# Packing the pair products into four tiles with staged SBUF moves, and running the MLP one chunk behind the Gram products

A Trainium2 kernel in raw Bass, reviewed for correctness before it was run.

## The reference

~~~python
import numpy as np
import jax
import jax.numpy as jnp
def _softmax(x, axis=-1):
    return jax.nn.softmax(x, axis=axis)
def _gelu(x):
    return jax.nn.gelu(x, approximate=True)
def _silu(x):
    return jax.nn.silu(x)
def _sigmoid(x):
    return jax.nn.sigmoid(x)
def _layernorm(x, axis=-1, eps=1e-05):
    m = jnp.mean(x, axis=axis, keepdims=True)
    v = jnp.var(x, axis=axis, keepdims=True)
    return (x - m) / jnp.sqrt(v + eps)
def _scatter_add(tgt, idx, src, axis=0):
    return tgt.at[idx].add(src)
def _segment_sum(src, seg, n):
    return jax.ops.segment_sum(src, seg, n)
kernel_name = 'mk_dlrm_tower_d1_rec_r8_636a32'
def setup_inputs(seed: int=0):
    np.random.seed(seed)
    _w = jnp.asarray
    def _rec_inputs():
        import jax
        import jax.numpy as jnp
        _tk = jax.random.key(seed)
        dense_ctx = jax.random.normal(jax.random.fold_in(_tk, 190), (512, 16), jnp.float32)
        ids = jnp.stack([jax.random.randint(jax.random.fold_in(_tk, 200 + f), (512,), 0, v, jnp.int32) for f, v in enumerate([1250, 12500, 125000, 1000, 1000, 1250, 1250, 1000, 1000, 1250, 1250, 12500, 1000, 1000, 12500, 12500, 1000, 1250, 1250, 1000, 1000, 1250, 12500, 1250, 12500, 1250, 1000])], axis=1)
        tbl_0 = 0.05 * jax.random.normal(jax.random.fold_in(_tk, 500 + 0), (1250, 128), jnp.float32)
        tbl_1 = 0.05 * jax.random.normal(jax.random.fold_in(_tk, 500 + 1), (12500, 128), jnp.float32)
        tbl_2 = 0.05 * jax.random.normal(jax.random.fold_in(_tk, 500 + 2), (125000, 128), jnp.float32)
        tbl_3 = 0.05 * jax.random.normal(jax.random.fold_in(_tk, 500 + 3), (1000, 128), jnp.float32)
        tbl_4 = 0.05 * jax.random.normal(jax.random.fold_in(_tk, 500 + 4), (1000, 128), jnp.float32)
        tbl_5 = 0.05 * jax.random.normal(jax.random.fold_in(_tk, 500 + 5), (1250, 128), jnp.float32)
        tbl_6 = 0.05 * jax.random.normal(jax.random.fold_in(_tk, 500 + 6), (1250, 128), jnp.float32)
        tbl_7 = 0.05 * jax.random.normal(jax.random.fold_in(_tk, 500 + 7), (1000, 128), jnp.float32)
        tbl_8 = 0.05 * jax.random.normal(jax.random.fold_in(_tk, 500 + 8), (1000, 128), jnp.float32)
        tbl_9 = 0.05 * jax.random.normal(jax.random.fold_in(_tk, 500 + 9), (1250, 128), jnp.float32)
        tbl_10 = 0.05 * jax.random.normal(jax.random.fold_in(_tk, 500 + 10), (1250, 128), jnp.float32)
        tbl_11 = 0.05 * jax.random.normal(jax.random.fold_in(_tk, 500 + 11), (12500, 128), jnp.float32)
        tbl_12 = 0.05 * jax.random.normal(jax.random.fold_in(_tk, 500 + 12), (1000, 128), jnp.float32)
        tbl_13 = 0.05 * jax.random.normal(jax.random.fold_in(_tk, 500 + 13), (1000, 128), jnp.float32)
        tbl_14 = 0.05 * jax.random.normal(jax.random.fold_in(_tk, 500 + 14), (12500, 128), jnp.float32)
        tbl_15 = 0.05 * jax.random.normal(jax.random.fold_in(_tk, 500 + 15), (12500, 128), jnp.float32)
        tbl_16 = 0.05 * jax.random.normal(jax.random.fold_in(_tk, 500 + 16), (1000, 128), jnp.float32)
        tbl_17 = 0.05 * jax.random.normal(jax.random.fold_in(_tk, 500 + 17), (1250, 128), jnp.float32)
        tbl_18 = 0.05 * jax.random.normal(jax.random.fold_in(_tk, 500 + 18), (1250, 128), jnp.float32)
        tbl_19 = 0.05 * jax.random.normal(jax.random.fold_in(_tk, 500 + 19), (1000, 128), jnp.float32)
        tbl_20 = 0.05 * jax.random.normal(jax.random.fold_in(_tk, 500 + 20), (1000, 128), jnp.float32)
        tbl_21 = 0.05 * jax.random.normal(jax.random.fold_in(_tk, 500 + 21), (1250, 128), jnp.float32)
        tbl_22 = 0.05 * jax.random.normal(jax.random.fold_in(_tk, 500 + 22), (12500, 128), jnp.float32)
        tbl_23 = 0.05 * jax.random.normal(jax.random.fold_in(_tk, 500 + 23), (1250, 128), jnp.float32)
        tbl_24 = 0.05 * jax.random.normal(jax.random.fold_in(_tk, 500 + 24), (12500, 128), jnp.float32)
        tbl_25 = 0.05 * jax.random.normal(jax.random.fold_in(_tk, 500 + 25), (1250, 128), jnp.float32)
        tbl_26 = 0.05 * jax.random.normal(jax.random.fold_in(_tk, 500 + 26), (1000, 128), jnp.float32)
        _rk = jax.random.fold_in(_tk, 7)
        W_top1 = 0.0521996 * jax.random.normal(jax.random.fold_in(_tk, 801), (367, 512), jnp.float32)
        W_top2 = 0.0441942 * jax.random.normal(jax.random.fold_in(_tk, 802), (512, 256), jnp.float32)
        W_top3 = 0.0625 * jax.random.normal(jax.random.fold_in(_tk, 803), (256, 1), jnp.float32)
        b_top1 = jnp.zeros((512,), jnp.float32)
        b_top2 = jnp.zeros((256,), jnp.float32)
        return (dense_ctx, ids, tbl_0, tbl_1, tbl_2, tbl_3, tbl_4, tbl_5, tbl_6, tbl_7, tbl_8, tbl_9, tbl_10, tbl_11, tbl_12, tbl_13, tbl_14, tbl_15, tbl_16, tbl_17, tbl_18, tbl_19, tbl_20, tbl_21, tbl_22, tbl_23, tbl_24, tbl_25, tbl_26, W_top1, b_top1, W_top2, b_top2, W_top3)
    dense_ctx, ids, tbl_0, tbl_1, tbl_2, tbl_3, tbl_4, tbl_5, tbl_6, tbl_7, tbl_8, tbl_9, tbl_10, tbl_11, tbl_12, tbl_13, tbl_14, tbl_15, tbl_16, tbl_17, tbl_18, tbl_19, tbl_20, tbl_21, tbl_22, tbl_23, tbl_24, tbl_25, tbl_26, W_top1, b_top1, W_top2, b_top2, W_top3 = _rec_inputs()
    def _L0_rec_setup():
        import jax, jax.numpy as jnp
        import numpy as np
        NUM_FEATURES = 27
        EMBED_DIM = 128
        BATCH = 4096
        key = jax.random.key(seed)
        inputs = jax.random.normal(key, (BATCH, NUM_FEATURES, EMBED_DIM), dtype=jnp.float32)
        return {'inputs': inputs}
    _L0_rec_all = _L0_rec_setup()
    _L0_rec_in = {k: v for k, v in _L0_rec_all.items() if k in ()}
    del _L0_rec_all
    return {'dense_ctx': dense_ctx, 'ids': ids, 'tbl_0': tbl_0, 'tbl_1': tbl_1, 'tbl_2': tbl_2, 'tbl_3': tbl_3, 'tbl_4': tbl_4, 'tbl_5': tbl_5, 'tbl_6': tbl_6, 'tbl_7': tbl_7, 'tbl_8': tbl_8, 'tbl_9': tbl_9, 'tbl_10': tbl_10, 'tbl_11': tbl_11, 'tbl_12': tbl_12, 'tbl_13': tbl_13, 'tbl_14': tbl_14, 'tbl_15': tbl_15, 'tbl_16': tbl_16, 'tbl_17': tbl_17, 'tbl_18': tbl_18, 'tbl_19': tbl_19, 'tbl_20': tbl_20, 'tbl_21': tbl_21, 'tbl_22': tbl_22, 'tbl_23': tbl_23, 'tbl_24': tbl_24, 'tbl_25': tbl_25, 'tbl_26': tbl_26, 'W_top1': W_top1, 'b_top1': b_top1, 'W_top2': W_top2, 'b_top2': b_top2, 'W_top3': W_top3}
def reference(dense_ctx, ids, tbl_0, tbl_1, tbl_2, tbl_3, tbl_4, tbl_5, tbl_6, tbl_7, tbl_8, tbl_9, tbl_10, tbl_11, tbl_12, tbl_13, tbl_14, tbl_15, tbl_16, tbl_17, tbl_18, tbl_19, tbl_20, tbl_21, tbl_22, tbl_23, tbl_24, tbl_25, tbl_26, W_top1, b_top1, W_top2, b_top2, W_top3):
    import jax
    import jax.numpy as jnp
    def _L0_rec_ref(inputs):
        import jax, jax.numpy as jnp
        import numpy as np
        NUM_FEATURES = 27
        EMBED_DIM = 128
        BATCH = 4096
        interactions = jnp.einsum('bnd,bmd->bnm', inputs, inputs)
        n = inputs.shape[1]
        i, j = jnp.triu_indices(n, k=1)
        return interactions[:, i, j]
    e = jnp.stack([tbl_0[ids[:, 0]], tbl_1[ids[:, 1]], tbl_2[ids[:, 2]], tbl_3[ids[:, 3]], tbl_4[ids[:, 4]], tbl_5[ids[:, 5]], tbl_6[ids[:, 6]], tbl_7[ids[:, 7]], tbl_8[ids[:, 8]], tbl_9[ids[:, 9]], tbl_10[ids[:, 10]], tbl_11[ids[:, 11]], tbl_12[ids[:, 12]], tbl_13[ids[:, 13]], tbl_14[ids[:, 14]], tbl_15[ids[:, 15]], tbl_16[ids[:, 16]], tbl_17[ids[:, 17]], tbl_18[ids[:, 18]], tbl_19[ids[:, 19]], tbl_20[ids[:, 20]], tbl_21[ids[:, 21]], tbl_22[ids[:, 22]], tbl_23[ids[:, 23]], tbl_24[ids[:, 24]], tbl_25[ids[:, 25]], tbl_26[ids[:, 26]]], axis=1)
    z = _L0_rec_ref(e)
    z = z.reshape(z.shape[0], -1)
    h = jnp.concatenate([z, dense_ctx], axis=1)
    h = jnp.maximum(h @ W_top1 + b_top1, 0.0)
    h = jnp.maximum(h @ W_top2 + b_top2, 0.0)
    y = h @ W_top3
    return y
_drawn_inputs = setup_inputs
def setup_inputs(seed=0):
    import zlib
    import numpy as np
    out = dict(_drawn_inputs(seed))
    spreads = {'b_top1': (0.0, 0.1), 'b_top2': (0.0, 0.1)}
    factors = {}
    for name, (base, spread) in spreads.items():
        noise = np.random.default_rng([zlib.crc32(name.encode()), seed]).standard_normal(out[name].shape)
        drawn = base * np.exp(spread * noise) if base else spread * noise
        out[name] = jnp.asarray(drawn.astype(out[name].dtype))
    for name, factor in factors.items():
        out[name] = (out[name] * factor).astype(out[name].dtype)
    return out
~~~

## The kernel before

This version passed the check below.

~~~python
from contextlib import ExitStack
import concourse.bass as bass
from concourse import mybir
F32 = mybir.dt.float32
F32R = mybir.dt.float32r
I32 = mybir.dt.int32
U32 = mybir.dt.uint32
ALU = mybir.AluOpType
ACT = mybir.ActivationFunctionType
P = 128
QUAD = 32
QUADS = P // QUAD
BANK = 512
TGROUP = 4
PICK_ROWS = 8
ROWBUFS = 3
WARMUP = 12
H1_ORDER = (2, 3, 0, 1)
PICKED = (3, 4, 7, 8, 12, 13, 16, 19)
def pair_place(lower, upper):
    return (upper - 1) % QUADS, lower, (upper - 1) // QUADS
def slot_order(features):
    return list(PICKED) + [t for t in range(features) if t not in PICKED]
def dlrm_tower(nc, ids, ids_picked, dense, picked, gathered, w1, b1, w2, b2, w3, out):
    K = len(picked)
    F = K + len(gathered)
    CHUNKS = ids.shape[1]
    DROWS, B = dense.shape[1:]
    D = gathered[0].shape[1]
    TILES, H1 = w1.shape[1:]
    H2 = w2.shape[2]
    OB1, OB2 = H1 // P, H2 // P
    PR = picked[0].shape[0] // PICK_ROWS
    BLOCKS = P // QUADS
    REGION = 2 * (BANK // P)
    REGIONS = BLOCKS // REGION
    assert D == P and B == CHUNKS * P == BANK and F <= QUAD - DROWS and OB1 == 4 and OB2 == 2
    assert TILES == pair_place(0, F - 1)[2] + 1 and CHUNKS == ROWBUFS + 1
    GROUPS = [(a, min(a + TGROUP, F)) for a in range(K, F, TGROUP)]
    NG = len(GROUPS)
    LASTK = PICK_ROWS - 1
    HALFK = PICK_ROWS // 2
    assert K >= TILES and K >= NG and NG % 2 == 1
    with ExitStack() as ctx:
        def sb(name, shape, dt=F32):
            return ctx.enter_context(nc.sbuf_tensor(name, shape, dt))
        def ps(name, shape):
            return ctx.enter_context(nc.psum_tensor(name, shape, F32))
        def sem(name):
            return ctx.enter_context(nc.semaphore(name))
        idx = sb("idx", [P, CHUNKS, F - K], I32)
        rows = sb("rows", [P, ROWBUFS, F - K, D])
        embT = sb("embT", [P, CHUNKS, BLOCKS, QUADS, QUAD])
        pairs = sb("pairs", [P, TILES, B])
        ident = sb("ident", [P, P])
        w1_sb = sb("w1_sb", [P, TILES, H1])
        w2_sb = sb("w2_sb", [P, OB1, H2])
        w3_sb = sb("w3_sb", [P, OB2])
        b1_sb = sb("b1_sb", [P, OB1])
        b2_sb = sb("b2_sb", [P, OB2])
        zero = sb("zero", [P, 1])
        h1 = sb("h1", [P, 2, OB1, P])
        h2 = sb("h2", [P, 2, OB2, P])
        y_sb = sb("y_sb", [1, B])
        rownum = sb("rownum", [PR, PICK_ROWS])
        wanted = sb("wanted", [PR, 2, B], I32)
        table = sb("table", [PR, 2, PICK_ROWS, D])
        high = sb("high", [PR, 2, PICK_ROWS, D], F32R)
        low = sb("low", [PR, 2, PICK_ROWS, D], F32R)
        onehot = sb("onehot", [PR, 2, PICK_ROWS, B], F32R)
        last_negated = sb("last_negated", [PR, 1])
        one = sb("one", [PR, 1])
        off = sb("off", [PR, B])
        tp = [ps(f"tp{i}", [P, TGROUP, P]) for i in range(2)]
        gram = [ps(f"gram{i}", [P, REGION, P]) for i in range(2)]
        acc = [ps(f"acc{i}", [P, BANK]) for i in range(2)]
        s_ids = sem("s_ids")
        s_w1 = sem("s_w1")
        s_small = sem("s_small")
        s_dense = sem("s_dense")
        s_y = sem("s_y")
        s_rownum = sem("s_rownum")
        s_table = [sem(f"s_table{i}") for i in range(2)]
        s_wanted = [sem(f"s_wanted{i}") for i in range(2)]
        s_gath = [[sem(f"s_gath{c}_{q}") for q in range(NG)] for c in range(CHUNKS)]
        s_zeroident = sem("s_zeroident")
        s_zero = sem("s_zero")
        s_ident = sem("s_ident")
        s_padded = sem("s_padded")
        s_cleared = sem("s_cleared")
        s_onehot = sem("s_onehot")
        s_lasthot = sem("s_lasthot")
        s_consts = sem("s_consts")
        s_negated = sem("s_negated")
        s_off = sem("s_off")
        s_high = sem("s_high")
        s_low = sem("s_low")
        s_pick = sem("s_pick")
        s_pickout = sem("s_pickout")
        s_tp = sem("s_tp")
        s_emb = [sem(f"s_emb{i}") for i in range(2)]
        s_gram = sem("s_gram")
        s_pairs = [sem(f"s_pairs_{e}") for e in ("dve", "act")]
        s_h1 = sem("s_h1")
        s_h1out = [sem(f"s_h1out{i}") for i in range(2)]
        s_h2 = sem("s_h2")
        s_h2out = [sem(f"s_h2out{i}") for i in range(2)]
        s_yacc = sem("s_yacc")
        s_yout = sem("s_yout")
        def h1_bank(o):
            return acc[o][:, 0:P] if o < 2 else gram[o - 2][:, 0, :]
        def emb_out(copy, n):
            a, b = GROUPS[n % NG]
            return copy(embT[:, n // NG, :, :, a:b].rearrange("d g s t -> d s g t"),
                        tp[n % 2][:, 0:b - a, :].rearrange("d t (s g) -> d s g t", s=QUADS))
        def pairs_out(copy, c, h, quadrants):
            for s in quadrants:
                b0 = c * P + s * BLOCKS + h * REGION
                for j in range(QUADS):
                    uppers = range(1 + j, F, QUADS)
                    at = s * (F - 1) + j
                    src = gram[h % 2][QUAD * s:QUAD * s + F, :, at:at + QUADS * (len(uppers) - 1) + 1:QUADS]
                    last = copy(pairs[QUAD * j:QUAD * j + F, 0:len(uppers), b0:b0 + REGION],
                                src.rearrange("p g r -> p r g"))
            return last
        def groups_after(c, o):
            if c + 1 == CHUNKS:
                return []
            after = {None: [0, 1], 2: [2], 3: [3], 0: [], 1: range(4, NG)}
            if c == 0:
                after = {None: [2, 3], 2: [], 3: [], 0: [], 1: range(4, NG)}
            return [NG * (c + 1) + q for q in after[o] if q < NG]
        block = ctx.enter_context(nc.Block())
        @block.sync
        def _(sp):
            def load_picked(i):
                if i >= 2:
                    sp.wait_ge(s_onehot, (i - 1) * LASTK)
                    sp.wait_ge(s_lasthot, i - 1)
                sp.dma_start(wanted[:, i % 2, :],
                             ids_picked[i:i + 1, :].to_broadcast([PR, B])).then_inc(s_wanted[i % 2], 16)
                if i >= 2:
                    sp.wait_ge(s_low, i - 1)
                rows_of = picked[i].rearrange("(p k) d -> p k d", k=PICK_ROWS)
                cut = PR // 16 * 16
                for a, b in ((0, cut), (cut, PR)):
                    sp.dma_start(table[a:b, i % 2, :, :], rows_of[a:b]).then_inc(s_table[i % 2], 16)
            sp.dma_start(idx[:, :, :], ids).then_inc(s_ids, 16)
            load_picked(0)
            load_picked(1)
            sp.dma_start(w2_sb[:, :, :], w2).then_inc(s_small, 16)
            sp.dma_start(w3_sb[:, :], w3).then_inc(s_small, 16)
            sp.dma_start(b1_sb[:, :], b1).then_inc(s_small, 16)
            sp.dma_start(b2_sb[:, :], b2).then_inc(s_small, 16)
            for i in range(2, K):
                load_picked(i)
            sp.dma_start(w1_sb[:, :, :], w1).then_inc(s_w1, 16)
            sp.wait_ge(s_cleared, 1)
            for j in range(QUADS):
                top = QUAD * (j + 1)
                sp.dma_start(pairs[top - DROWS:top, 0, :], dense[j]).then_inc(s_dense, 16)
            for c in range(CHUNKS):
                sp.wait_ge(s_yout, c + 1)
                sp.dma_start(out[c], y_sb[0:1, c * P:(c + 1) * P]).then_inc(s_y, 16)
            sp.wait_ge(s_y, 16 * CHUNKS)
        @block.gpsimd
        def _(pool):
            nc.gpsimd.iota(rownum[:, :], base=0, pattern=[[1, PICK_ROWS]], channel_multiplier=PICK_ROWS,
                           allow_small_or_imprecise_dtypes=True).then_inc(s_rownum, 1)
            nc.gpsimd.iota(last_negated[:, :], base=-LASTK, pattern=[[0, 1]], channel_multiplier=-PICK_ROWS,
                           allow_small_or_imprecise_dtypes=True).then_inc(s_negated, 1)
            nc.gpsimd.memset(ident[:, :], 0.0).then_inc(s_zeroident, 1)
            pool.wait_ge(s_zeroident, 1)
            nc.gpsimd.affine_select(out=ident[:, :], in_=ident[:, :], compare_op=ALU.not_equal, fill=1.0,
                                    base=0, pattern=[[-1, P]], channel_multiplier=1).then_inc(s_ident, 1)
            pool.wait_ge(s_ids, 16)
            for c in range(CHUNKS):
                if c == ROWBUFS:
                    pool.wait_ge(s_tp, NG)
                for q, (a, b) in enumerate(GROUPS):
                    for t in range(a - K, b - K):
                        pool.indirect_dma_start(
                            rows[:, c % ROWBUFS, t, :], None, gathered[t],
                            bass.IndirectOffsetOnAxis(ap=idx[:, c, t:t + 1].bitcast(U32), axis=0),
                        ).then_inc(s_gath[c][q], 16)
        @block.tensor
        def _(pe):
            def pick(i):
                pe.wait_ge(s_high, i + 1)
                if i >= 2:
                    pe.wait_ge(s_pickout, i - 1)
                for k in range(HALFK):
                    pe.wait_ge(s_onehot, i * LASTK + k + 1)
                    nc.tensor.matmul(acc[i % 2][:, :], high[:, i % 2, k, :], onehot[:, i % 2, k, :],
                                     start=(k == 0), stop=False)
                pe.wait_ge(s_low, i + 1)
                for k in range(HALFK):
                    nc.tensor.matmul(acc[i % 2][:, :], low[:, i % 2, k, :], onehot[:, i % 2, k, :],
                                     start=False, stop=False)
                for k in (LASTK, *range(HALFK, LASTK)):
                    if k == LASTK:
                        pe.wait_ge(s_lasthot, i + 1)
                    else:
                        pe.wait_ge(s_onehot, i * LASTK + k + 1)
                    for part in (high, low):
                        last = nc.tensor.matmul(acc[i % 2][:, :], part[:, i % 2, k, :], onehot[:, i % 2, k, :],
                                                start=False, stop=(k == LASTK - 1 and part is low))
                last.then_inc(s_pick, 1)
            def transposes(n):
                c, q = n // NG, n % NG
                a, b = GROUPS[q]
                pe.wait_ge(s_gath[c][q], 16 * (b - a))
                if n >= 2:
                    pe.wait_ge(s_emb[n % 2], n // 2)
                for t in range(a, b):
                    last = nc.tensor.transpose(tp[n % 2][:, t - a, :], rows[:, c % ROWBUFS, t - K, :], ident[:, :])
                last.then_inc(s_tp, 1)
            def gram_region(c, h):
                n = c * REGIONS + h
                if h < 2 and c > 0:
                    pe.wait_ge(s_h1out[h], 2 * c - 1)
                if n >= 2:
                    for e in range(2):
                        pe.wait_ge(s_pairs[e], n - 1)
                for i in range(REGION):
                    four = embT[:, c, h * REGION + i, :, :]
                    last = nc.tensor.matmul(
                        gram[h % 2][:, i, 0:QUADS * (F - 1)].rearrange("p (s n) -> p s n", s=QUADS),
                        four.rearrange("d s n -> d (s n)"), four[:, :, 1:F], start=True, stop=True)
                last.then_inc(s_gram, 1)
            def layer1(c, o):
                for r in range(TILES):
                    last = nc.tensor.matmul(h1_bank(o), w1_sb[:, r, o * P:(o + 1) * P],
                                            pairs[:, r, c * P:(c + 1) * P], start=(r == 0), stop=(r == TILES - 1))
                last.then_inc(s_h1, 1)
            def layer2(c, o):
                if o == 0:
                    pe.wait_ge(s_h1out[0], 2 * c + 2)
                for n, i in enumerate(H1_ORDER):
                    if n % 2 == 1 and o == 0:
                        pe.wait_ge(s_h1out[1], 2 * c + n // 2 + 1)
                    last = nc.tensor.matmul(acc[o][:, 0:P], w2_sb[:, i, o * P:(o + 1) * P],
                                            h1[:, c % 2, i, :], start=(n == 0), stop=(n == OB1 - 1))
                last.then_inc(s_h2, 1)
            def layer3(c):
                for i in range(OB2):
                    pe.wait_ge(s_h2out[i], c + 1)
                    last = nc.tensor.matmul(acc[0][0:1, 0:P], w3_sb[:, i:i + 1], h2[:, c % 2, i, :],
                                            start=(i == 0), stop=(i == OB2 - 1))
                last.then_inc(s_yacc, 1)
            pe.wait_ge(s_ident, 1)
            for _ in range(WARMUP):
                nc.tensor.matmul(acc[1][:, 0:P], ident[:, :], ident[:, :], start=True, stop=True)
            for i in range(K):
                pick(i)
                if i < NG:
                    transposes(i)
            transposes(NG)
            transposes(NG + 1)
            pe.wait_ge(s_padded, 1)
            pe.wait_ge(s_pickout, K)
            for c in range(CHUNKS):
                if c > 0:
                    layer2(c - 1, 0)
                for bank in range(2):
                    pe.wait_ge(s_emb[bank], (NG * (c + 1) + 1 - bank) // 2)
                for h in range(REGIONS):
                    gram_region(c, h)
                for n in groups_after(c, None):
                    transposes(n)
                if c > 0:
                    layer2(c - 1, 1)
                if c == 0:
                    pe.wait_ge(s_w1, 16)
                    pe.wait_ge(s_small, 64)
                    pe.wait_ge(s_dense, 16 * QUADS)
                for e in range(2):
                    pe.wait_ge(s_pairs[e], REGIONS * (c + 1))
                for o in H1_ORDER:
                    if o == 0 and c > 0:
                        pe.wait_ge(s_yout, c)
                    layer1(c, o)
                    for n in groups_after(c, o):
                        transposes(n)
                    if o == 2 and c > 0:
                        layer3(c - 1)
            for o in range(OB2):
                layer2(CHUNKS - 1, o)
            layer3(CHUNKS - 1)
        @block.vector
        def _(dve):
            def transposed(n):
                if n == NG or (n % 2 == 0 and n > NG):
                    dve.wait_ge(s_tp, n + 1)
                    emb_out(nc.vector.tensor_copy, n).then_inc(s_emb[n % 2], 1)
            def h1_block(c, o):
                dve.wait_ge(s_h1, c * OB1 + H1_ORDER.index(o) + 1)
                nc.vector.tensor_scalar(h1[:, c % 2, o, :], h1_bank(o), b1_sb[:, o:o + 1], 0.0,
                                        ALU.add, ALU.max).then_inc(s_h1out[0], 1)
            def h2_block(c):
                dve.wait_ge(s_h2, c * OB2 + 1)
                nc.vector.tensor_scalar(h2[:, c % 2, 0, :], acc[0][:, 0:P], b2_sb[:, 0:1], 0.0,
                                        ALU.add, ALU.max).then_inc(s_h2out[0], 1)
            def y_row(c):
                dve.wait_ge(s_yacc, c + 1)
                nc.vector.tensor_copy(y_sb[0:1, c * P:(c + 1) * P], acc[0][0:1, 0:P]).then_inc(s_yout, 1)
            nc.vector.memset(zero[:, :], 0.0).then_inc(s_zero, 1)
            nc.vector.memset(one[:, :], 1.0).then_inc(s_consts, 1)
            dve.wait_ge(s_rownum, 1)
            for i in range(K):
                dve.wait_ge(s_wanted[i % 2], 16 * (i // 2 + 1))
                if i >= 2:
                    dve.wait_ge(s_pick, i - 1)
                for k in range(LASTK):
                    if k == HALFK:
                        dve.wait_ge(s_high, i + 1)
                        nc.vector.tensor_tensor(low[:, i % 2], table[:, i % 2], high[:, i % 2].bitcast(F32),
                                                ALU.subtract).then_inc(s_low, 1)
                    nc.vector.tensor_scalar(onehot[:, i % 2, k, :], wanted[:, i % 2, :], rownum[:, k:k + 1],
                                            None, ALU.is_equal).then_inc(s_onehot, 1)
            transposed(NG)
            transposed(NG + 1)
            dve.wait_ge(s_cleared, TILES)
            dve.wait_ge(s_small, 64)
            for c in range(CHUNKS):
                if c > 0:
                    h2_block(c - 1)
                for h in range(REGIONS):
                    dve.wait_ge(s_gram, c * REGIONS + h + 1)
                    pairs_out(nc.vector.tensor_copy, c, h, (0, 1)).then_inc(s_pairs[0], 1)
                for n in groups_after(c, None):
                    transposed(n)
                for o in H1_ORDER:
                    if o % 2 == 0:
                        h1_block(c, o)
                    for n in groups_after(c, o):
                        transposed(n)
                    if o == 2 and c > 0:
                        y_row(c - 1)
            h2_block(CHUNKS - 1)
            y_row(CHUNKS - 1)
        @block.scalar
        def _(act):
            def transposed(n):
                if n < NG or (n % 2 == 1 and n > NG):
                    act.wait_ge(s_tp, n + 1)
                    emb_out(nc.scalar.copy, n).then_inc(s_emb[n % 2], 1)
            def h1_block(c, o):
                act.wait_ge(s_h1, c * OB1 + H1_ORDER.index(o) + 1)
                nc.scalar.activation(h1[:, c % 2, o, :], h1_bank(o), ACT.Relu,
                                     bias=b1_sb[:, o:o + 1]).then_inc(s_h1out[1], 1)
            def h2_block(c):
                act.wait_ge(s_h2, c * OB2 + 2)
                nc.scalar.activation(h2[:, c % 2, 1, :], acc[1][:, 0:P], ACT.Relu,
                                     bias=b2_sb[:, 1:2]).then_inc(s_h2out[1], 1)
            def split(i):
                act.wait_ge(s_table[i % 2], 32 * (i // 2 + 1))
                if i >= 2:
                    act.wait_ge(s_pick, i - 1)
                nc.scalar.copy(high[:, i % 2], table[:, i % 2]).then_inc(s_high, 1)
            def last_onehot(i):
                act.wait_ge(s_wanted[i % 2], 16 * (i // 2 + 1))
                if i >= 1:
                    act.wait_ge(s_lasthot, i)
                if i >= 2:
                    act.wait_ge(s_pick, i - 1)
                nc.scalar.activation(off[:, :], wanted[:, i % 2, :], ACT.Abs,
                                     bias=last_negated[:, :]).then_inc(s_off, 1)
                act.wait_ge(s_off, i + 1)
                nc.scalar.activation(onehot[:, i % 2, LASTK, :], off[:, :], ACT.Relu,
                                     bias=one[:, :], scale=-1.0).then_inc(s_lasthot, 1)
            act.wait_ge(s_zero, 1)
            pads = embT[:, :, :, :, F:QUAD].rearrange("d c g s n -> d (c g s) n")
            nc.scalar.copy(pads, zero[:, :].unsqueeze(2).to_broadcast(list(pads.shape))).then_inc(s_padded, 1)
            act.wait_ge(s_negated, 1)
            act.wait_ge(s_consts, 1)
            split(0)
            last_onehot(0)
            split(1)
            last_onehot(1)
            for i in range(K):
                if i < TILES:
                    nc.scalar.copy(pairs[:, i, :], zero[:, :].to_broadcast([P, B])).then_inc(s_cleared, 1)
                act.wait_ge(s_pick, i + 1)
                if i + 2 < K:
                    split(i + 2)
                nc.scalar.copy(embT[:, :, :, :, i].rearrange("d c g s -> d c s g"),
                               acc[i % 2][:, :].rearrange("d (c s g) -> d c s g", c=CHUNKS, s=QUADS),
                               ).then_inc(s_pickout, 1)
                if i + 2 < K:
                    last_onehot(i + 2)
                if i < NG:
                    transposed(i)
            act.wait_ge(s_cleared, TILES)
            act.wait_ge(s_small, 64)
            for c in range(CHUNKS):
                for h in range(REGIONS):
                    act.wait_ge(s_gram, c * REGIONS + h + 1)
                    pairs_out(nc.scalar.copy, c, h, (2, 3)).then_inc(s_pairs[1], 1)
                for n in groups_after(c, None):
                    transposed(n)
                if c > 0:
                    h2_block(c - 1)
                for o in H1_ORDER:
                    if o % 2 == 1:
                        h1_block(c, o)
                    for n in groups_after(c, o):
                        transposed(n)
            h2_block(CHUNKS - 1)
def kernel(**inputs):
    import numpy as np
    import concourse.bacc as bacc
    from concourse.bass_utils import run_bass_kernel_spmd
    ids, dense, w1 = inputs["ids"], inputs["dense_ctx"], inputs["W_top1"]
    B, F = ids.shape
    h1 = w1.shape[1]
    drows = dense.shape[1] // QUADS
    order = slot_order(F)
    slot_of = {t: n for n, t in enumerate(order)}
    tiles = pair_place(0, F - 1)[2] + 1
    placed = np.zeros((QUADS, QUAD, tiles, h1), w1.dtype)
    pair = 0
    for t in range(F):
        for u in range(t + 1, F):
            lower, upper = sorted((slot_of[t], slot_of[u]))
            placed[pair_place(lower, upper)] = w1[pair]
            pair += 1
    placed[:, QUAD - drows:, 0] = w1[pair:].reshape(QUADS, drows, h1)
    K = len(PICKED)
    laid = {
        "ids": ids[:, order[K:]].reshape(B // P, P, F - K).transpose(1, 0, 2),
        "ids_picked": ids[:, order[:K]].T,
        "dense": dense.T.reshape(QUADS, drows, B),
        "w1": placed.reshape(P, tiles, h1),
        "b1": inputs["b_top1"].reshape(-1, P).T,
        "w2": inputs["W_top2"].reshape(h1 // P, P, -1).transpose(1, 0, 2),
        "b2": inputs["b_top2"].reshape(-1, P).T,
        "w3": inputs["W_top3"].reshape(-1, P).T,
    }
    for t in range(F):
        laid[f"tbl_{t}"] = inputs[f"tbl_{t}"]
    nc = bacc.Bacc("TRN2", target_bir_lowering=False, num_devices=1)
    arrays, ap = {}, {}
    for name, a in laid.items():
        a = np.ascontiguousarray(a)
        arrays[f"in_{name}_dram"] = a
        ap[name] = nc.dram_tensor(f"in_{name}_dram", a.shape, mybir.dt.from_np(a.dtype), kind="ExternalInput").ap()
    out = nc.dram_tensor("out_y_dram", (B // P, 1, P), F32, kind="ExternalOutput").ap()
    tables = [ap[f"tbl_{t}"] for t in order]
    dlrm_tower(nc, ap["ids"], ap["ids_picked"], ap["dense"], tables[:K], tables[K:],
               ap["w1"], ap["b1"], ap["w2"], ap["b2"], ap["w3"], out)
    r = run_bass_kernel_spmd(nc, [arrays], core_ids=[0])
    return r.results[0]["out_y_dram"].reshape(B, 1)
~~~

## The change

The change shrinks the first layer's contraction from seven tiles to four. The pairs of the ten lowest upper slots are staged and moved by DMA into unused rows of tiles 0 to 2, and the dense rows go to tile 3. Layers 1 and 2 of a chunk now run after the next chunk's Gram matmuls and layer 3 one chunk later, so the moves and evacuations are hidden. The last chunk starts layer 1 early on the tile that needs no move and finishes its blocks in the order 2, 3, 0, 1. A ninth 1000-row table is picked by one-hot matmul instead of being gathered.

~~~diff
--- before.py
+++ after.py
@@ -14,29 +14,41 @@
 TGROUP = 4
 PICK_ROWS = 8
 ROWBUFS = 3
 WARMUP = 12
-H1_ORDER = (2, 3, 0, 1)
-PICKED = (3, 4, 7, 8, 12, 13, 16, 19)
-def pair_place(lower, upper):
-    return (upper - 1) % QUADS, lower, (upper - 1) // QUADS
+TILES = 4
+PICKED = (3, 4, 7, 8, 12, 13, 16, 19, 20)
+def low_columns(features):
+    return features - 1 - QUADS * TILES
+def pair_place(lower, upper, features):
+    low = low_columns(features)
+    if upper > low:
+        return (upper - low - 1) % QUADS, lower, (upper - low - 1) // QUADS
+    return (upper - 1) // (TILES - 1), moved_row(features) + lower, (upper - 1) % (TILES - 1)
+def moved_row(features):
+    return features - 1 - QUADS
 def slot_order(features):
     return list(PICKED) + [t for t in range(features) if t not in PICKED]
 def dlrm_tower(nc, ids, ids_picked, dense, picked, gathered, w1, b1, w2, b2, w3, out):
     K = len(picked)
     F = K + len(gathered)
     CHUNKS = ids.shape[1]
     DROWS, B = dense.shape[1:]
     D = gathered[0].shape[1]
-    TILES, H1 = w1.shape[1:]
+    H1 = w1.shape[2]
     H2 = w2.shape[2]
     OB1, OB2 = H1 // P, H2 // P
     PR = picked[0].shape[0] // PICK_ROWS
     BLOCKS = P // QUADS
     REGION = 2 * (BANK // P)
     REGIONS = BLOCKS // REGION
     assert D == P and B == CHUNKS * P == BANK and F <= QUAD - DROWS and OB1 == 4 and OB2 == 2
-    assert TILES == pair_place(0, F - 1)[2] + 1 and CHUNKS == ROWBUFS + 1
+    LOW = low_columns(F)
+    MOVED = moved_row(F)
+    PER_QUADRANT = TILES - 1
+    MOVES = -(-LOW // PER_QUADRANT)
+    assert 0 < LOW <= QUADS * PER_QUADRANT and MOVED + LOW <= QUAD and CHUNKS == ROWBUFS + 1
+    assert w1.shape[1] == TILES
     GROUPS = [(a, min(a + TGROUP, F)) for a in range(K, F, TGROUP)]
     NG = len(GROUPS)
     LASTK = PICK_ROWS - 1
     HALFK = PICK_ROWS // 2
@@ -51,8 +63,9 @@
         idx = sb("idx", [P, CHUNKS, F - K], I32)
         rows = sb("rows", [P, ROWBUFS, F - K, D])
         embT = sb("embT", [P, CHUNKS, BLOCKS, QUADS, QUAD])
         pairs = sb("pairs", [P, TILES, B])
+        stage = sb("stage", [LOW, 2, LOW, P])
         ident = sb("ident", [P, P])
         w1_sb = sb("w1_sb", [P, TILES, H1])
         w2_sb = sb("w2_sb", [P, OB1, H2])
         w3_sb = sb("w3_sb", [P, OB2])
@@ -100,8 +113,9 @@
         s_tp = sem("s_tp")
         s_emb = [sem(f"s_emb{i}") for i in range(2)]
         s_gram = sem("s_gram")
         s_pairs = [sem(f"s_pairs_{e}") for e in ("dve", "act")]
+        s_moved = [sem(f"s_moved{i}") for i in range(2)]
         s_h1 = sem("s_h1")
         s_h1out = [sem(f"s_h1out{i}") for i in range(2)]
         s_h2 = sem("s_h2")
         s_h2out = [sem(f"s_h2out{i}") for i in range(2)]
@@ -114,23 +128,35 @@
             return copy(embT[:, n // NG, :, :, a:b].rearrange("d g s t -> d s g t"),
                         tp[n % 2][:, 0:b - a, :].rearrange("d t (s g) -> d s g t", s=QUADS))
         def pairs_out(copy, c, h, quadrants):
             for s in quadrants:
-                b0 = c * P + s * BLOCKS + h * REGION
+                b0 = s * BLOCKS + h * REGION
+                rows_of = gram[h % 2][QUAD * s:QUAD * s + F]
                 for j in range(QUADS):
-                    uppers = range(1 + j, F, QUADS)
-                    at = s * (F - 1) + j
-                    src = gram[h % 2][QUAD * s:QUAD * s + F, :, at:at + QUADS * (len(uppers) - 1) + 1:QUADS]
-                    last = copy(pairs[QUAD * j:QUAD * j + F, 0:len(uppers), b0:b0 + REGION],
-                                src.rearrange("p g r -> p r g"))
+                    at = s * (F - 1) + LOW + j
+                    copy(pairs[QUAD * j:QUAD * j + F, :, c * P + b0:c * P + b0 + REGION],
+                         rows_of[:, :, at:at + QUADS * (TILES - 1) + 1:QUADS].rearrange("p g r -> p r g"))
+                last = copy(stage[:, c % 2, :, b0:b0 + REGION],
+                            rows_of[0:LOW, :, s * (F - 1):s * (F - 1) + LOW].rearrange("p g r -> p r g"))
             return last
+        H1_LAST = (2, 3, 0, 1)
+        def h1_order(c):
+            return H1_LAST if c == CHUNKS - 1 else tuple(range(OB1))
+        def moved_count(c):
+            return 16 * MOVES * (c // 2 + 1)
+        def h1_done(c, o):
+            return c * OB1 + h1_order(c).index(o) + 1
+        def h1_left(c, o):
+            return 2 * c + h1_order(c).index(o) // 2 + 1
+        def y_bank(c):
+            return acc[0][0:1, 0:P] if c < CHUNKS - 2 else tp[c % 2][0:1, 0, :]
         def groups_after(c, o):
+            if c == 0:
+                return range(NG + 2, 2 * NG)
             if c + 1 == CHUNKS:
                 return []
-            after = {None: [0, 1], 2: [2], 3: [3], 0: [], 1: range(4, NG)}
-            if c == 0:
-                after = {None: [2, 3], 2: [], 3: [], 0: [], 1: range(4, NG)}
-            return [NG * (c + 1) + q for q in after[o] if q < NG]
+            after = [range(0, 2), range(2, 3), range(3, 4), range(4, NG)][o]
+            return [NG * (c + 1) + q for q in after]
         block = ctx.enter_context(nc.Block())
         @block.sync
         def _(sp):
             def load_picked(i):
@@ -154,15 +180,25 @@
             sp.dma_start(b2_sb[:, :], b2).then_inc(s_small, 16)
             for i in range(2, K):
                 load_picked(i)
             sp.dma_start(w1_sb[:, :, :], w1).then_inc(s_w1, 16)
-            sp.wait_ge(s_cleared, 1)
+            sp.wait_ge(s_cleared, TILES)
             for j in range(QUADS):
                 top = QUAD * (j + 1)
-                sp.dma_start(pairs[top - DROWS:top, 0, :], dense[j]).then_inc(s_dense, 16)
-            for c in range(CHUNKS):
+                sp.dma_start(pairs[top - DROWS:top, TILES - 1, :], dense[j]).then_inc(s_dense, 16)
+            def store_y(c):
                 sp.wait_ge(s_yout, c + 1)
                 sp.dma_start(out[c], y_sb[0:1, c * P:(c + 1) * P]).then_inc(s_y, 16)
+            for c in range(CHUNKS):
+                for e in range(2):
+                    sp.wait_ge(s_pairs[e], REGIONS * (c + 1))
+                for j in range(MOVES):
+                    u0, u1 = PER_QUADRANT * j, min(PER_QUADRANT * (j + 1), LOW)
+                    sp.dma_start(pairs[QUAD * j + MOVED:QUAD * j + MOVED + u1, 0:u1 - u0, c * P:(c + 1) * P],
+                                 stage[0:u1, c % 2, u0:u1, :]).then_inc(s_moved[c % 2], 16)
+                if c > 0:
+                    store_y(c - 1)
+            store_y(CHUNKS - 1)
             sp.wait_ge(s_y, 16 * CHUNKS)
         @block.gpsimd
         def _(pool):
             nc.gpsimd.iota(rownum[:, :], base=0, pattern=[[1, PICK_ROWS]], channel_multiplier=PICK_ROWS,
@@ -216,10 +252,10 @@
                     last = nc.tensor.transpose(tp[n % 2][:, t - a, :], rows[:, c % ROWBUFS, t - K, :], ident[:, :])
                 last.then_inc(s_tp, 1)
             def gram_region(c, h):
                 n = c * REGIONS + h
-                if h < 2 and c > 0:
-                    pe.wait_ge(s_h1out[h], 2 * c - 1)
+                if h < 2 and c >= 2:
+                    pe.wait_ge(s_h1out[h], h1_left(c - 2, 2 + h))
                 if n >= 2:
                     for e in range(2):
                         pe.wait_ge(s_pairs[e], n - 1)
                 for i in range(REGION):
@@ -227,26 +263,31 @@
                     last = nc.tensor.matmul(
                         gram[h % 2][:, i, 0:QUADS * (F - 1)].rearrange("p (s n) -> p s n", s=QUADS),
                         four.rearrange("d s n -> d (s n)"), four[:, :, 1:F], start=True, stop=True)
                 last.then_inc(s_gram, 1)
-            def layer1(c, o):
-                for r in range(TILES):
+            def layer1(c, o, tiles=range(TILES)):
+                if tiles[0] == 0 and c < CHUNKS - 1 or tiles[0] == TILES - 1:
+                    first = tiles[0]
+                else:
+                    first = None
+                for r in tiles:
                     last = nc.tensor.matmul(h1_bank(o), w1_sb[:, r, o * P:(o + 1) * P],
-                                            pairs[:, r, c * P:(c + 1) * P], start=(r == 0), stop=(r == TILES - 1))
-                last.then_inc(s_h1, 1)
+                                            pairs[:, r, c * P:(c + 1) * P], start=(r == first),
+                                            stop=(r == tiles[-1] and tiles[0] == 0))
+                if tiles[0] == 0:
+                    last.then_inc(s_h1, 1)
             def layer2(c, o):
-                if o == 0:
-                    pe.wait_ge(s_h1out[0], 2 * c + 2)
-                for n, i in enumerate(H1_ORDER):
-                    if n % 2 == 1 and o == 0:
-                        pe.wait_ge(s_h1out[1], 2 * c + n // 2 + 1)
+                for i in h1_order(c):
+                    if o == 0:
+                        pe.wait_ge(s_h1out[i % 2], h1_left(c, i))
                     last = nc.tensor.matmul(acc[o][:, 0:P], w2_sb[:, i, o * P:(o + 1) * P],
-                                            h1[:, c % 2, i, :], start=(n == 0), stop=(n == OB1 - 1))
+                                            h1[:, c % 2, i, :], start=(i == h1_order(c)[0]),
+                                            stop=(i == h1_order(c)[-1]))
                 last.then_inc(s_h2, 1)
             def layer3(c):
                 for i in range(OB2):
                     pe.wait_ge(s_h2out[i], c + 1)
-                    last = nc.tensor.matmul(acc[0][0:1, 0:P], w3_sb[:, i:i + 1], h2[:, c % 2, i, :],
+                    last = nc.tensor.matmul(y_bank(c), w3_sb[:, i:i + 1], h2[:, c % 2, i, :],
                                             start=(i == 0), stop=(i == OB2 - 1))
                 last.then_inc(s_yacc, 1)
             pe.wait_ge(s_ident, 1)
             for _ in range(WARMUP):
@@ -259,52 +300,63 @@
             transposes(NG + 1)
             pe.wait_ge(s_padded, 1)
             pe.wait_ge(s_pickout, K)
             for c in range(CHUNKS):
-                if c > 0:
-                    layer2(c - 1, 0)
                 for bank in range(2):
                     pe.wait_ge(s_emb[bank], (NG * (c + 1) + 1 - bank) // 2)
                 for h in range(REGIONS):
                     gram_region(c, h)
-                for n in groups_after(c, None):
-                    transposes(n)
-                if c > 0:
-                    layer2(c - 1, 1)
+                    if h == 0 and c >= 2:
+                        layer3(c - 2)
                 if c == 0:
+                    for n in groups_after(c, None):
+                        transposes(n)
+                    continue
+                if c == 1:
                     pe.wait_ge(s_w1, 16)
                     pe.wait_ge(s_small, 64)
                     pe.wait_ge(s_dense, 16 * QUADS)
-                for e in range(2):
-                    pe.wait_ge(s_pairs[e], REGIONS * (c + 1))
-                for o in H1_ORDER:
-                    if o == 0 and c > 0:
-                        pe.wait_ge(s_yout, c)
-                    layer1(c, o)
+                pe.wait_ge(s_moved[(c - 1) % 2], moved_count(c - 1))
+                for o in range(OB1):
+                    if o == 0 and c >= 2:
+                        pe.wait_ge(s_yout, c - 1)
+                    if o >= 2:
+                        for e in range(2):
+                            pe.wait_ge(s_pairs[e], REGIONS * c + o + 1)
+                    layer1(c - 1, o)
                     for n in groups_after(c, o):
                         transposes(n)
-                    if o == 2 and c > 0:
-                        layer3(c - 1)
+                for o in range(OB2):
+                    layer2(c - 1, o)
+            c = CHUNKS - 1
+            for o in H1_LAST:
+                if o < 2:
+                    pe.wait_ge(s_h2out[o], c)
+                layer1(c, o, [TILES - 1])
+            layer3(c - 1)
+            pe.wait_ge(s_moved[c % 2], moved_count(c))
+            for o in H1_LAST:
+                layer1(c, o, range(TILES - 1))
             for o in range(OB2):
-                layer2(CHUNKS - 1, o)
-            layer3(CHUNKS - 1)
+                layer2(c, o)
+            layer3(c)
         @block.vector
         def _(dve):
             def transposed(n):
                 if n == NG or (n % 2 == 0 and n > NG):
                     dve.wait_ge(s_tp, n + 1)
                     emb_out(nc.vector.tensor_copy, n).then_inc(s_emb[n % 2], 1)
             def h1_block(c, o):
-                dve.wait_ge(s_h1, c * OB1 + H1_ORDER.index(o) + 1)
+                dve.wait_ge(s_h1, h1_done(c, o))
                 nc.vector.tensor_scalar(h1[:, c % 2, o, :], h1_bank(o), b1_sb[:, o:o + 1], 0.0,
                                         ALU.add, ALU.max).then_inc(s_h1out[0], 1)
             def h2_block(c):
                 dve.wait_ge(s_h2, c * OB2 + 1)
                 nc.vector.tensor_scalar(h2[:, c % 2, 0, :], acc[0][:, 0:P], b2_sb[:, 0:1], 0.0,
                                         ALU.add, ALU.max).then_inc(s_h2out[0], 1)
             def y_row(c):
                 dve.wait_ge(s_yacc, c + 1)
-                nc.vector.tensor_copy(y_sb[0:1, c * P:(c + 1) * P], acc[0][0:1, 0:P]).then_inc(s_yout, 1)
+                nc.vector.tensor_copy(y_sb[0:1, c * P:(c + 1) * P], y_bank(c)).then_inc(s_yout, 1)
             nc.vector.memset(zero[:, :], 0.0).then_inc(s_zero, 1)
             nc.vector.memset(one[:, :], 1.0).then_inc(s_consts, 1)
             dve.wait_ge(s_rownum, 1)
             for i in range(K):
@@ -322,32 +374,36 @@
             transposed(NG + 1)
             dve.wait_ge(s_cleared, TILES)
             dve.wait_ge(s_small, 64)
             for c in range(CHUNKS):
-                if c > 0:
-                    h2_block(c - 1)
+                if c >= 2:
+                    h2_block(c - 2)
+                    dve.wait_ge(s_moved[c % 2], moved_count(c - 2))
                 for h in range(REGIONS):
                     dve.wait_ge(s_gram, c * REGIONS + h + 1)
                     pairs_out(nc.vector.tensor_copy, c, h, (0, 1)).then_inc(s_pairs[0], 1)
-                for n in groups_after(c, None):
-                    transposed(n)
-                for o in H1_ORDER:
-                    if o % 2 == 0:
-                        h1_block(c, o)
+                    if h == 0 and c >= 2:
+                        y_row(c - 2)
+                for o in range(OB1) if c > 0 else [None]:
+                    if c > 0 and o % 2 == 0:
+                        h1_block(c - 1, o)
                     for n in groups_after(c, o):
                         transposed(n)
-                    if o == 2 and c > 0:
-                        y_row(c - 1)
-            h2_block(CHUNKS - 1)
-            y_row(CHUNKS - 1)
+            c = CHUNKS - 1
+            h2_block(c - 1)
+            y_row(c - 1)
+            h1_block(c, 2)
+            h1_block(c, 0)
+            h2_block(c)
+            y_row(c)
         @block.scalar
         def _(act):
             def transposed(n):
                 if n < NG or (n % 2 == 1 and n > NG):
                     act.wait_ge(s_tp, n + 1)
                     emb_out(nc.scalar.copy, n).then_inc(s_emb[n % 2], 1)
             def h1_block(c, o):
-                act.wait_ge(s_h1, c * OB1 + H1_ORDER.index(o) + 1)
+                act.wait_ge(s_h1, h1_done(c, o))
                 nc.scalar.activation(h1[:, c % 2, o, :], h1_bank(o), ACT.Relu,
                                      bias=b1_sb[:, o:o + 1]).then_inc(s_h1out[1], 1)
             def h2_block(c):
                 act.wait_ge(s_h2, c * OB2 + 2)
@@ -393,21 +449,24 @@
                     transposed(i)
             act.wait_ge(s_cleared, TILES)
             act.wait_ge(s_small, 64)
             for c in range(CHUNKS):
+                if c >= 2:
+                    h2_block(c - 2)
+                    act.wait_ge(s_moved[c % 2], moved_count(c - 2))
                 for h in range(REGIONS):
                     act.wait_ge(s_gram, c * REGIONS + h + 1)
                     pairs_out(nc.scalar.copy, c, h, (2, 3)).then_inc(s_pairs[1], 1)
-                for n in groups_after(c, None):
-                    transposed(n)
-                if c > 0:
-                    h2_block(c - 1)
-                for o in H1_ORDER:
-                    if o % 2 == 1:
-                        h1_block(c, o)
+                for o in range(OB1) if c > 0 else [None]:
+                    if c > 0 and o % 2 == 1:
+                        h1_block(c - 1, o)
                     for n in groups_after(c, o):
                         transposed(n)
-            h2_block(CHUNKS - 1)
+            c = CHUNKS - 1
+            h2_block(c - 1)
+            h1_block(c, 3)
+            h1_block(c, 1)
+            h2_block(c)
 def kernel(**inputs):
     import numpy as np
     import concourse.bacc as bacc
     from concourse.bass_utils import run_bass_kernel_spmd
@@ -416,23 +475,22 @@
     h1 = w1.shape[1]
     drows = dense.shape[1] // QUADS
     order = slot_order(F)
     slot_of = {t: n for n, t in enumerate(order)}
-    tiles = pair_place(0, F - 1)[2] + 1
-    placed = np.zeros((QUADS, QUAD, tiles, h1), w1.dtype)
+    placed = np.zeros((QUADS, QUAD, TILES, h1), w1.dtype)
     pair = 0
     for t in range(F):
         for u in range(t + 1, F):
             lower, upper = sorted((slot_of[t], slot_of[u]))
-            placed[pair_place(lower, upper)] = w1[pair]
+            placed[pair_place(lower, upper, F)] = w1[pair]
             pair += 1
-    placed[:, QUAD - drows:, 0] = w1[pair:].reshape(QUADS, drows, h1)
+    placed[:, QUAD - drows:, TILES - 1] = w1[pair:].reshape(QUADS, drows, h1)
     K = len(PICKED)
     laid = {
         "ids": ids[:, order[K:]].reshape(B // P, P, F - K).transpose(1, 0, 2),
         "ids_picked": ids[:, order[:K]].T,
         "dense": dense.T.reshape(QUADS, drows, B),
-        "w1": placed.reshape(P, tiles, h1),
+        "w1": placed.reshape(P, TILES, h1),
         "b1": inputs["b_top1"].reshape(-1, P).T,
         "w2": inputs["W_top2"].reshape(h1 // P, P, -1).transpose(1, 0, 2),
         "b2": inputs["b_top2"].reshape(-1, P).T,
         "w3": inputs["W_top3"].reshape(-1, P).T,
~~~

## The check

The check is the build for the chip, then a run in the instruction-level simulator with its race detector on. The run must end, and the outputs must be finite and agree with the reference within bounds. The ways it can end:

A. it passes
B. a data race: two accesses to the same memory (SBUF, PSUM or DRAM) that nothing orders, a PSUM bank conflict among them
C. a semaphore race: a wait that different increments can meet, or an increment or clear that is not ordered with a wait and can change what the wait sees
D. deadlock or hang: instructions wait on each other for ever, whether the build finds the cycle, the simulator stops, or the run times out
E. NaN or inf turns up in an output or on the way
F. wrong values: finite, but they differ from the reference by more than the check allows
G. a read of memory that was never written or still holds another tile's data, or an access out of bounds
H. the build refuses the kernel: no space, an operand or instruction that the hardware rules do not allow, or a check of the builder such as low-precision accumulation
I. the chip stops the program with an error

## The review, before the run

The constants are F=27, K=9, NG=5, LOW=10, MOVED=22, MOVES=4, CHUNKS=4 and REGIONS=4.

**Layout: safe.**
- Upper slots 11..26 go to quadrant `(upper-11)%4`, tile `(upper-11)//4`. Tile 2 needs at most row 21, so rows 22..31 of tiles 0..2 are free.
- Moved pairs use row 22+lower, quadrant u//3 and tile u%3, with u=upper-1. The DMA of `stage[0:u1, c % 2, u0:u1, :]` matches this.
- Dense rows 28..31 sit in tile 3, which no move touches, and they wait for `s_cleared` at 4.
- Unused rows hold zeros or finite Gram values under zero weights.
- `stage` is fully written: four s by four h by eight columns gives 128.

**Stage and pairs: safe.**
- SP waits for both `s_pairs` at 4(c+1) before the moves.
- Each chunk adds 64 to `s_moved[c%2]`. DVE and ACT wait for 64 before reusing a slot at c=2 and c=3.
- PE waits for 64, 64, 128 and 128 for chunks 0 to 3.
- The later increments on each semaphore depend on Gram work that PE issues after its earlier wait, so no wait is ambiguous.

**Gram banks: safe.**
- `layer1(c-1, 2)` waits for `s_pairs` at 4c+3 and o=3 waits for 4c+4, so the regions in `gram[0]` and `gram[1]` are consumed.
- The next chunk's `gram_region` waits for `h1_left(c - 2, 2 + h)`, which is 2 at c=2 and 4 at c=3.

**tp and y: safe.**
- Transposes run n=0..19, each once.
- `y_bank` uses `tp` only for chunks 2 and 3. By then `s_emb` has been waited to 10 on both banks.
- `layer3(2)` does not disturb the open accumulation groups in `acc` and `gram`, because it has its own bank.

**Split layer 1: safe.**
- Tile 3 has start=True, and tiles 0..2 accumulate with start=False.
- `s_h1` is incremented only by the second part.
- `acc[o]` is guarded by `s_h2out[o]` at 3.

**Progress: safe.** SP issues each chunk's moves before it blocks on the previous chunk's `store_y`. PE, DVE and ACT meet in consistent order, including the tail.

**Space: safe.** SBUF comes to about 192 KiB per partition, less than before. PSUM still fills eight banks.

**Least trusted: `layer2` for the last chunk.** `acc[0]` is both `h1_bank(0)` and the output of `layer2(c, 0)`. PE must therefore not start `layer2(c, 0)` until DVE's `h1_block(c, 0)` has read it.

The old code enforced this with `pe.wait_ge(s_h1out[0], 2 * c + 2)` ahead of every matmul. The new code waits per operand with `pe.wait_ge(s_h1out[i % 2], h1_left(c, i))`.

For c=0..2 the order is 0, 1, 2, 3. The first wait is for block 0 itself, at 2c+1, so the bank is free.

For c=3, `h1_order` returns (2, 3, 0, 1). The first operand is i=2, and `h1_left(3, 2)` = 6+0+1 = 7. DVE runs `h1_block(c, 2)`, which brings `s_h1out[0]` to 7, and then `h1_block(c, 0)`, which brings it to 8.

After the wait for 7, PE issues a start=True matmul into `acc[0][:, 0:P]`. The wait for i=3 concerns ACT only, and the wait for 8 comes at the third matmul. Two matmuls can therefore write `acc[0]` while DVE still reads layer 1's block 0 from it.

No other edge covers this. DVE starts that read at `s_h1` >= 15, and PE passes only `layer1(3, 1)`, which has no wait, before layer 2. The three matmuls of that call may usually give DVE enough time, but they order nothing.

The PSUM page of the Trainium skill says that a TensorE write and a VectorE read of one bank and quadrant need a semaphore between them. A race detector should report the pair even when the timing leaves the values right. `layer2(3, 1)` is safe, because `s_h1out[1]` has reached 8 by then.

Chances: A 6%, B 86%, C 2%, D 2%, E 0.5%, F 2%, G 0.5%, H 1%, I 0%.

Forecast: B

## The result

The version failed with a data race.

~~~text
PsumBankConflict: PSUM bank conflict (core 0): DVE READ(acc0) and the earlier PE WRITE(acc0) both use PSUM bank 6, partitions 0-31, and nothing orders them: the earlier instruction is PE instruction #452 and engine DVE is only synchronized with PE instructions through #447. Two engines may not access one 2048-byte PSUM bank within the same 32-partition quadrant at the same time, reads included and whether or not their bytes overlap (here partitions 0-127 on PE and 0-127 on DVE): the bank is one single-ported RAM per partition and the hardware does not arbitrate. On trn2 the NEFF runs to completion and NRT reports TRAINIUM_NC_ERROR_TYPE_PSUM_COLLISION (NRT_EXEC_COMPLETED_WITH_ERR, code 1004), a colliding read can return corrupted data and a colliding Activation or DVE write is mostly dropped; measured for every pairing of a PE write, an Activation read or write and a DVE read or write in one block, clean across quadrants and across banks. Order the two with a semaphore wait, or put them on different banks. (neuron-cc's scheduler fences such pairs, in a pass concourse does not run; Tile serializes the accesses to each PSUM bank.)
Prior Instruction I-1045 :  PE Matmult wait:S[s_h1out1]>=7 out=[dt.float32@acc0_set:[[512, 128], [1, 128]]] in=[dt.float32@h1_set+896:[[1024, 128], [1, 128]], dt.float32@w2_sb_set+768:[[1024, 128], [1, 128]]] start_tensor_calc=False stop_tensor_calc=False tile_size=(128, 128) tile_position=(0, 0) 
Current Instruction I-1383 : DVE TensorScalarPtr wait:S[s_h1]>=15 out=[dt.float32@h1_set+512:[[1024, 128], [1, 128]]] in=[dt.float32@acc0_set:[[512, 128], [1, 128]], dt.float32@b1_sb_set:[[4, 128], [1, 1]], 0] op0=AluOpType.add reverse0=False op1=AluOpType.max reverse1=False apply_transpose=False is_tensor_scalar_addr=False is_scalar_tensor_tensor=False is_tensor_tensor_scan=False negate_second_output=False  update:S[s_h1out0]++1
~~~

## The repair

A later version passed the same check. Against the failing version:

~~~diff
--- before.py
+++ after.py
@@ -147,6 +147,8 @@
             return c * OB1 + h1_order(c).index(o) + 1
         def h1_left(c, o):
             return 2 * c + h1_order(c).index(o) // 2 + 1
+        def h2_bank(c, o):
+            return h1_bank(h1_order(c)[o])
         def y_bank(c):
             return acc[0][0:1, 0:P] if c < CHUNKS - 2 else tp[c % 2][0:1, 0, :]
         def groups_after(c, o):
@@ -275,14 +277,17 @@
                                             stop=(r == tiles[-1] and tiles[0] == 0))
                 if tiles[0] == 0:
                     last.then_inc(s_h1, 1)
-            def layer2(c, o):
-                for i in h1_order(c):
-                    if o == 0:
-                        pe.wait_ge(s_h1out[i % 2], h1_left(c, i))
-                    last = nc.tensor.matmul(acc[o][:, 0:P], w2_sb[:, i, o * P:(o + 1) * P],
-                                            h1[:, c % 2, i, :], start=(i == h1_order(c)[0]),
-                                            stop=(i == h1_order(c)[-1]))
-                last.then_inc(s_h2, 1)
+            def layer2(c):
+                order = h1_order(c)
+                for i in order:
+                    pe.wait_ge(s_h1out[i % 2], h1_left(c, i))
+                    for o in range(OB2):
+                        if i == order[0] and o == 1:
+                            pe.wait_ge(s_h1out[1], h1_left(c, order[1]))
+                        last = nc.tensor.matmul(h2_bank(c, o), w2_sb[:, i, o * P:(o + 1) * P],
+                                                h1[:, c % 2, i, :], start=(i == order[0]), stop=(i == order[-1]))
+                        if i == order[-1]:
+                            last.then_inc(s_h2, 1)
             def layer3(c):
                 for i in range(OB2):
                     pe.wait_ge(s_h2out[i], c + 1)
@@ -325,8 +330,7 @@
                     layer1(c - 1, o)
                     for n in groups_after(c, o):
                         transposes(n)
-                for o in range(OB2):
-                    layer2(c - 1, o)
+                layer2(c - 1)
             c = CHUNKS - 1
             for o in H1_LAST:
                 if o < 2:
@@ -336,8 +340,7 @@
             pe.wait_ge(s_moved[c % 2], moved_count(c))
             for o in H1_LAST:
                 layer1(c, o, range(TILES - 1))
-            for o in range(OB2):
-                layer2(c, o)
+            layer2(c)
             layer3(c)
         @block.vector
         def _(dve):
@@ -351,7 +354,7 @@
                                         ALU.add, ALU.max).then_inc(s_h1out[0], 1)
             def h2_block(c):
                 dve.wait_ge(s_h2, c * OB2 + 1)
-                nc.vector.tensor_scalar(h2[:, c % 2, 0, :], acc[0][:, 0:P], b2_sb[:, 0:1], 0.0,
+                nc.vector.tensor_scalar(h2[:, c % 2, 0, :], h2_bank(c, 0), b2_sb[:, 0:1], 0.0,
                                         ALU.add, ALU.max).then_inc(s_h2out[0], 1)
             def y_row(c):
                 dve.wait_ge(s_yacc, c + 1)
@@ -407,7 +410,7 @@
                                      bias=b1_sb[:, o:o + 1]).then_inc(s_h1out[1], 1)
             def h2_block(c):
                 act.wait_ge(s_h2, c * OB2 + 2)
-                nc.scalar.activation(h2[:, c % 2, 1, :], acc[1][:, 0:P], ACT.Relu,
+                nc.scalar.activation(h2[:, c % 2, 1, :], h2_bank(c, 1), ACT.Relu,
                                      bias=b2_sb[:, 1:2]).then_inc(s_h2out[1], 1)
             def split(i):
                 act.wait_ge(s_table[i % 2], 32 * (i // 2 + 1))
~~~

## Which parts matter

Each of these was run through the same check:

- only the part of the repair at lines 150 to 150 (from `def y_bank(c):`) of the failing version: failed with a data race, as before
- the repair without its part at lines 354 to 354 (from `nc.vector.tensor_scalar(h2[:, c % 2, 0, :], acc[0][:, 0:P], b2_sb[:, 0`) of the failing version: gave wrong values ("output 0 (512, 1): relative error 4.694e-01 (under 2e-2 is asked for); farthest at (457, 0): 0.223452627658844 for -0.07968762516975403")
- the repair without its part at lines 410 to 410 (from `nc.scalar.activation(h2[:, c % 2, 1, :], acc[1][:, 0:P], ACT.Relu,`) of the failing version: gave wrong values ("output 0 (512, 1): relative error 6.012e-01 (under 2e-2 is asked for); farthest at (390, 0): 0.4761461317539215 for 0.08453228324651718")

## Why

**The fault.** In chunk 3, `acc[0]` has two roles. `h1_bank(0)` is `acc[0][:, 0:P]`, the layer 1 sum that DVE's `h1_block(c, 0)` reads. The same columns are the output of `layer2(c, 0)`.

The old code held PE back with `pe.wait_ge(s_h1out[0], 2 * c + 2)` before the first matmul. The new code waits per operand with `pe.wait_ge(s_h1out[i % 2], h1_left(c, i))`. That wait says the operand in `h1` is ready. It says nothing about the output bank.

**The count.**
- Chunks 0 to 2 leave `s_h1` at 12 and each `s_h1out` at 6.
- PE finishes layer 1 of chunk 3 in the order 2, 3, 0, 1, so `s_h1` becomes 13, 14, 15, 16.
- DVE runs `h1_block(c, 2)`, which takes `s_h1out[0]` to 7, then `h1_block(c, 0)`, which waits for `s_h1` >= 15 and takes it to 8.
- In `layer2(3, 0)` the first operand is i=2 and waits only for 7. The second is i=3 and waits for `s_h1out[1]` >= 7. The wait for 8 stands before the third matmul.

The message fits this. Offset 896 in `h1` is 512 + 3·128, which is slot 1, i=3. Offset 768 in `w2_sb` is 3·256, which is i=3, o=0. The DVE output at offset 512 is slot 1, o=0. If #447 is the last matmul of `layer1(3, 0)`, which raises `s_h1` to 15, then #448 to #450 are `layer1(3, 1)` and #451 and #452 are the i=2 and i=3 matmuls. By the code the i=2 matmul, with start=True, is just as unordered, though the message names only the i=3 one.

Chunks 0 to 2 are clean, because their order starts with block 0. The wait for the first operand is then also the wait for the bank.

**The repair.** `h2_bank(c, o)` returns `h1_bank(h1_order(c)[o])`. For chunk 3 that is `gram[0]` and `gram[1]`; for earlier chunks it is still `acc[0]` and `acc[1]`. Output o=0 now goes to the bank of the first finished block, so the wait for the first operand frees it in every chunk. `acc[0]` is no longer written by layer 2 in chunk 3. This cures the fault; it does not just silence the check.

The new loop issues o=1 right after o=0 for each operand, so it needs the extra wait `pe.wait_ge(s_h1out[1], h1_left(c, order[1]))` to protect the second bank. The changed call sites follow from the new signature.

**What the runs of parts decide.** The definition of `h2_bank` alone leaves the race as it was. Leaving either reader on `acc[0]` or `acc[1]` gives wrong values with no race reported, so those two lines are needed to follow the moved output. The farthest rows, 457 and 390, both lie in chunk 3 (384 to 511), the only chunk whose banks moved.

**Not settled.** The `layer2` body was not run in parts. By the code, changing the loop nest is not needed for the cure: `h2_bank` in the old nest, or the old `2 * c + 2` wait put back, should also order the pair (both not run). The values the failing version would have given are not shown.

## On a chip

It can fail there, depending on timing: the PSUM page of the Trainium skill says that a TensorE write and a VectorE read meeting on one bank and quadrant raise a collision error, and that colliding reads return wrong data. If the PE write lands wholly before the read, the code shows that DVE would take layer 2 partial sums for block 0 of layer 1 and spoil the last 128 outputs without a collision. Neither outcome was run on a chip.

## The review in hindsight

The forecast and the place were right. The step that decided it was to evaluate `h1_left(3, 2)` as 7 and set it beside DVE's order, in which block 0 comes second and brings the count to 8. Checking chunks 0 to 2 separately showed why only the reordered chunk breaks.

One remark was too mild: "The three matmuls of that call may usually give DVE enough time". The message names the PE write as the earlier instruction and the DVE read as the current one. The remark counted slack from `s_h1` >= 15, but DVE runs `h1_block(c, 2)` first. So those three matmuls need not give the read any lead.

## What to carry to other kernels

When one wait is split into waits per operand, list everything the old wait protected: the operands read and also the bank written. If an accumulator bank is reused as the next layer's output, check that the wait before the first matmul covers the last reader of that bank, and check it for every order in which the blocks can finish. When the output moves to another bank, move its readers too: here, leaving either one behind gave wrong values with no race reported.
